# A change to a kernel

A Trainium2 kernel in raw Bass. Each change is traced through the code before it is run; then its result is given, and at the end why.

## The inputs

From the reference program:

~~~python
kernel_name = 'mk_cond_seq_d1_seqx_r2_8a3083'
~~~

The reference program's inputs, by name, type and shape:

~~~text
x: float32 [2, 2048, 512]
cond_1024: float32 [2, 512]
L0_cond_g1: float32 [512]
L0_cond_g2: float32 [512]
L0_cond_w_qkv: float32 [512, 1536]
L0_cond_b_qkv: float32 [1536]
L0_cond_w_ao: float32 [512, 512]
L0_cond_b_ao: float32 [512]
L0_cond_w_fc: float32 [512, 4096]
L0_cond_b_fc: float32 [4096]
L0_cond_w_fo: float32 [2048, 512]
L0_cond_b_fo: float32 [512]
L0_cond_w_t1: float32 [512, 1024]
L0_cond_b_t1: float32 [1024]
L0_cond_w_t2: float32 [512, 2048]
L0_cond_b_t2: float32 [2048]
~~~

## The kernel

This version passes the check below. Parts that the changes do not touch are left out, as marked.

~~~python
from contextlib import ExitStack
import concourse.bass as bass
from concourse import mybir
F32 = mybir.dt.float32
F32R = mybir.dt.float32r
ALU = mybir.AluOpType
ACT = mybir.ActivationFunctionType
AX = mybir.AxisListType
NB, T, D, H = 2, 2048, 512, 16
HD = D // H
F = 4 * D
P = 128
KT = D // P
TB = 512
SUB = TB // P
NJ = T // TB
GH = P // HD
NG = NB * H // GH
NK = T // P
UNITS = NG * NJ
# ... lines 21 to 25 left out
def f32(ap):
    return ap.bitcast(F32)
# ... lines 28 to 30 left out
    def sb(self, name, shape, dt=F32):
        return self.stack.enter_context(self.nc.sbuf_tensor(f"{self.stage}_{name}", shape, dt))
    def ps(self, name, banks):
        return self.stack.enter_context(self.nc.psum_tensor(f"{self.stage}_{name}", [P, banks, 512], F32))
    def sem(self, name):
        return self.stack.enter_context(self.nc.semaphore(f"{self.stage}_{name}"))
# ... lines 37 to 47 left out
def stage_p(nc, io, keep):
    with ExitStack() as stack:
# ... lines 50 to 59 left out
        rows_in, wt1_in, wt2_in, bc_in = m.sem("rows_in"), m.sem("wt1_in"), m.sem("wt2_in"), m.sem("bc_in")
        w_in = [m.sem(f"w_in{k}") for k in range(KT)]
        ident_done, rowsT, chan_ready, t1_done = m.sem("ident_done"), m.sem("rowsT"), m.sem("chan_ready"), m.sem("t1_done")
        own, hb_ready, gate_ready, zt_ready, t2_done = m.sem("own"), m.sem("hb_ready"), m.sem("gate_ready"), m.sem("zt_ready"), m.sem("t2_done")
        hi_done, later_in = m.sem("hi_done"), m.sem("later_in")
        chan, cond_ab, ident, ones = keep["chan"], keep["cond_ab"], keep["ident"], keep["ones"]
# ... lines 66 to 68 left out
        def _(sp):
            for name, at, n in (("b_t1", C_BT1, 8), ("b_t2", C_BT2, 16), ("g1", C_G1, 4), ("g2", C_G2, 4),
                                ("b_fc", C_BFC, 32)):
                sp.dma_start(rows[at:at + n, :], io[name].rearrange("(m p) -> m p", p=P)).then_inc(rows_in, 16)
            sp.dma_start(rows[C_BQK:C_BQK + 8, :],
                         io["b_qkv"][0:2 * D].rearrange("(m p) -> m p", p=P)).then_inc(rows_in, 16)
            sp.dma_start(rows[C_COND:C_COND + 8, :],
                         io["cond"].rearrange("b (k p) -> (b k) p", p=P)).then_inc(rows_in, 16)
            sp.dma_start(wt1[:], io["w_t1"].rearrange("(k p) n -> p k n", p=P)).then_inc(wt1_in, 16)
            sp.dma_start(wt2[:], io["w_t2"].rearrange("(k p) n -> p k n", p=P)).then_inc(wt2_in, 16)
            sp.dma_start(keep["x"][:], io["x"][0, 0:TB].rearrange("(s p) c -> p s c", p=P)).then_inc(later_in, 16)
            sp.dma_start(keep["w_ao"][:], io["w_ao"].rearrange("(k p) n -> p k n", p=P)).then_inc(later_in, 16)
            sp.wait_ge(later_in, 32)
        @block.scalar
# ... lines 83 to 95 stand in the diff
            pool.wait_ge(ident_done, 1)
            pool.affine_select(out=ident[:], in_=ident[:], compare_op=ALU.not_equal, fill=1.0, base=0,
                               pattern=[[-1, P]], channel_multiplier=1).then_inc(ident_done, 1)
            pool.memset(ones[:], 1.0).then_inc(ident_done, 1)
        @block.tensor
        def _(pe):
            pe.wait_ge(ident_done, 3)
            pe.wait_ge(rows_in, 7 * 16)
            pe.transpose(ps[:, 0, 0:C_ALL], rows[:], ident[0:C_ALL, 0:C_ALL]).then_inc(rowsT, 1)
# ... lines 105 to 107 left out
            for n in range(2 * KT):
                for k in range(KT):
                    last = pe.matmul(ps[:, 1, NB * n:NB * n + NB], wt1[:, k, n * P:(n + 1) * P], cond[:, k, :],
# ... lines 111 to 114 left out
            for n in range(4 * KT):
                for k in range(KT):
                    last = pe.matmul(ps[:, 0, 256 + NB * n:256 + NB * n + NB], wt2[:, k, n * P:(n + 1) * P],
# ... lines 118 to 150 left out
def stage_a(nc, io, keep, scratch):
    with ExitStack() as stack:
        m = Memory(nc, stack, "a")
        chan, cond_ab, ident = keep["chan"], keep["cond_ab"], keep["ident"]
        w_hi, w_lo, cos, sin, bv = keep["w_hi"], keep["w_lo"], keep["cos"], keep["sin"], keep["bv"]
# ... lines 156 to 159 left out
        h_hi = [m.sb(f"h_hi{s}", [P, KT, TB], F32R) for s in range(2)]
        h_lo = [m.sb(f"h_lo{s}", [P, KT, TB], F32R) for s in range(2)]
# ... lines 162 to 176 left out
        xv = io["x"].rearrange("b (j s p) c -> b j p s c", j=NJ, s=SUB)
        vv = scratch["v"].rearrange("(b g) p (j s) c -> b j s p g c", b=NB, j=NJ)
        block = stack.enter_context(nc.Block())
        def run(eng, body):
            with eng.Fori(0, NJ - 1) as it:
                for s in range(2):
                    body(it, s, True)
            for s in range(2):
                body(NJ - 1, s, s == 0)
# ... lines 186 to 193 left out
            def body(it, s, more):
                blk = 2 * it + s
                for t in range(NT):
                    tile = NT * blk + t
                    sp.wait_ge(hi_ready, tile + 1)
                    sp.dma_start(scratch["qk_hi"][t // KT, s * KT + t % KT, :, bass.ds(it * TB, TB)], f32(q_hi[:, t % 2, :])).then_inc(stored[t % 2], 16)
                    sp.wait_ge(lo_ready, tile + 1 + 2)
                    sp.dma_start(scratch["qk_lo"][t // KT, s * KT + t % KT, :, bass.ds(it * TB, TB)], f32(q_lo[:, t % 2, :])).then_inc(stored[t % 2], 16)
                if more and not (isinstance(it, int) and s == 0):
                    sp.wait_ge(xn_done, SUB * (blk + 2))
                    sp.dma_start(x[:], xv[s, it + 1]).then_inc(x_in, 16)
                for i in range(SUB):
                    sp.wait_ge(v_ready, SUB * blk + i + 1 + 2)
                    sp.dma_start(vv[s, it, i], vsb[:, i % 2, :].rearrange("p (g c) -> p g c", g=KT)).then_inc(v_stored[i % 2], 16)
# ... lines 208 to 225 left out
            def normalise(n):
                act.wait_ge(rstd_ready, n + 1)
                for i in range(SUB):
                    act.activation(xn[:, i, :], x[:, i, :], ACT.Copy, scale=y[:, i:i + 1]).then_inc(xn_done, 1)
# ... lines 230 to 272 left out
            def body(it, s, more):
                for t in range(NT):
                    tile = NT * (2 * it + s) + t
                    pool.wait_ge(q_ready, tile + 1 + 4)
                    pool.wait_ge(lo_ready, tile + 1)
                    pool.nop(nofuse=True)
                    pool.tensor_tensor(qc[:, t % 2, :], q[:, t % 2, :], cos[:, bass.ds(it * TB, TB)], ALU.mult).then_inc(qc_ready, 1)
# ... lines 280 to 345 left out
        def _(pe):
            pe.sem_inc(v_ps, 4)
            def transposes(n, lo, hi, first=False):
                pe.wait_ge(xn_done, SUB * (n + 1))
                for c in range(lo, hi):
                    if not (first and c < 2):
                        pe.wait_ge(hf_ready, KT * n + c + 1)
                    for i in range(SUB):
                        last = pe.transpose(ps_t[:, c % 2, i * P:(i + 1) * P], xn[:, i, c * P:(c + 1) * P], ident[:])
                    last.then_inc(xT_done, 1)
            transposes(0, 0, KT, first=True)
            def body(it, s, more):
                blk = 2 * it + s
                pe.wait_ge(h_ready, KT * (blk + 1) + 2)
                for t in range(NT):
                    pe.wait_ge(q_ready, NT * blk + t + 1)
                    n = 0
                    for k in range(KT):
                        for w, h in ((w_hi, h_hi), (w_hi, h_lo), (w_lo, h_hi)):
                            last = pe.matmul(ps_qk[:, t % 4, :], w[:, k, t * P:(t + 1) * P], h[s][:, k, :],
# ... lines 366 to 368 left out
                if more:
                    transposes(blk + 1, 0, 2)
                for i in range(SUB):
                    if i == 2 and more:
# ... lines 373 to 375 left out
                    for k in range(KT):
                        for w, h in ((w_hi, h_hi), (w_lo, h_hi), (w_hi, h_lo)):
                            last = pe.matmul(ps_v[:, i % 2, :], h[s][:, k, i * P:(i + 1) * P], w[:, k, 2 * D:3 * D],
                                             start=n == 0, stop=n == 3 * KT - 1)
# ... lines 380 to 389 stand in the diff
    with ExitStack() as stack:
        m = Memory(nc, stack, "b")
        ident, ones = keep["ident"], keep["ones"]
        KR, QR = 3 * HD, 3 * HD + 2
        ks = [m.sb(f"ks{i}", [QR, GH, T], F32R) for i in range(2)]
        qs = [m.sb(f"qs{i}", [QR, GH, TB], F32R) for i in range(4)]
# ... lines 396 to 426 stand in the diff
        qk_lo = scratch["qk_lo"].rearrange("k g (h d) n -> k g d h n", h=GH)
        block = stack.enter_context(nc.Block())
        def run(eng, body):
            with eng.Fori(0, UNITS // 8) as pair:
                for j in range(8):
# ... lines 432 to 441 stand in the diff
                    sp.dma_start(f32(qs[i][r * HD:(r + 1) * HD, :, :]), src[0, G, :, :, c * TB:(c + 1) * TB]).then_inc(q_in[i], 16)
            def load_maxima(n, i, qslot):
                for row, (src, ready, credit) in enumerate(((m_hi, mhi_ready, 0), (m_lo, mlo_ready, 1))):
                    sp.wait_ge(ready, n + 1 + credit)
                    sp.dma_start(scratch["m"][i, row].rearrange("(r p) -> r p", p=P), f32(src[:])).then_inc(m_out, 16)
# ... lines 447 to 468 stand in the diff
            load_queries(0, 1, 1)
            load_maxima(0, 0, 0)
# ... lines 471 to 486 stand in the diff
            sp.wait_ge(k_in[0], 48 * (NG // 2 + 1))
            sp.wait_ge(v_in[0], 16 * (NG // 2 + 1))
# ... lines 489 to 511 stand in the diff
                    for h in range(GH):
                        i = GH * kt + h
                        act.wait_ge(st_done, STEPS * (u + 1) + i + 1)
                        act.activation(pt[:, kt % RING, h, :], ps_s[:, i % LEAD, :], ACT.Exp,
# ... lines 516 to 552 stand in the diff
                    dve.wait_ge(max_ps, ITEMS * n + i + 1)
                    dve.tensor_reduce(mpart[slot][:, i // 4, i % 4:i % 4 + 1], ps_m[:, i % EARLY, :], AX.X, ALU.max).then_inc(max_done, 1)
            def finish_max(n, slot):
                dve.wait_ge(max_done, ITEMS * (n + 2))
# ... lines 557 to 579 stand in the diff
                    if kt == TURN:
# ... lines 581 to 600 stand in the diff
            pe.sem_inc(d_ps, 1)
            pe.sem_inc(st_done, STEPS)
            def maxima(n, kslot, qslot, lo, hi):
# ... lines 604 to 644 stand in the diff
                scores(0, 0, 0, h)
            def body(u, pair, j):
                kslot, qslot = j // 4 % 2, j % 4
                nj = j + 1
                nk, nq = nj // 4 % 2, nj % 4
                at = AHEAD
                for kt in range(NK):
                    i = GH * kt + LEAD
# ... lines 653 to 659 stand in the diff
                            if i < STEPS:
                                scores(u, kslot, qslot, i)
# ... lines 662 to 683 stand in the diff
                            pe.wait_ge(v_in[kslot], 16 * (pair + 1))
                    pe.wait_ge(p_ready, STEPS * (u + 1) + GH * (kt + 1))
# ... lines 686 to 706 stand in the diff
        xn = m.sb("xn", [P, SUB, D])
        junk = m.sb("junk", [P, SUB, D])
        ss, ms, root, y, e = (m.sb(n, [P, SUB]) for n in ("ss", "ms", "root", "rstd", "newton"))
        hf = m.sb("hf", [P, 2, TB])
# ... lines 711 to 746 stand in the diff
            for s in range(2):
                body(NJ - 1, s, False)
            sp.wait_ge(y0_stored, 16 * (2 * NJ + 1))
# ... lines 750 to 772 stand in the diff
                    last = act.activation(junk[:, i, :], x2[:, i, :], ACT.Square, accum_out=ss[:, i:i + 1])
                last.then_inc(ss_done, 1)
                act.wait_ge(ms_ready, blk + 1)
                act.activation(root[:], ms[:], ACT.Sqrt).then_inc(sqrt_done, 1)
                act.wait_ge(rstd_ready, blk + 1)
                act.wait_ge(xT_done, KT * (blk + 1))
                for i in range(SUB):
                    act.activation(xn[:, i, :], x2[:, i, :], ACT.Copy, scale=y[:, i:i + 1]).then_inc(xn_done, 1)
                for c in range(KT):
                    item = KT * blk + c
                    act.wait_ge(hf_ready, item + 1 + KT)
                    act.wait_ge(h_stored[c % 2], 32 * (2 * blk + c // 2 + 1))
                    act.activation(h_hi[:, c % 2, :], hf[:, c % 2, :], ACT.Copy).then_inc(hhi_done, 1)
                    act.wait_ge(hhi_done, item + 1 + 2)
# ... lines 787 to 793 stand in the diff
        def _(dve):
            dve.sem_inc(hf_ready, KT)
            dve.sem_inc(h_ready, 2)
            dve.sem_inc(x2_ready, 2 * SUB)
            dve.tensor_copy(w_hi[:], w_raw[:]).then_inc(whi_done, 1)
            dve.wait_ge(whi_done, 1)
            dve.tensor_tensor(w_lo[:], w_raw[:], f32(w_hi[:]), ALU.subtract).then_inc(w_ready, 1)
            def residual(it, s):
# ... lines 802 to 808 stand in the diff
                    dve.tensor_tensor(x2[:, i, :], ps_y[:, i, :], x[s][:, i, :], ALU.add).then_inc(x2_ready, 1)
            def body(it, s, more):
                blk = 2 * it + s
                dve.wait_ge(ss_done, blk + 1)
                dve.tensor_scalar(ms[:], ss[:], 1.0 / D, EPS, ALU.mult, ALU.add).then_inc(ms_ready, 1)
                rms_newton(dve, ms, root, y, e, sqrt_done, blk + 1, own, 4 * blk, rstd_ready)
                if more:
                    residual(it + s, 1 - s)
                for c in range(KT + 1):
                    item = KT * blk + c
                    if c < KT:
# ... lines 820 to 822 left out
                        dve.tensor_scalar(hf[:, c % 2, :], ps_t[:, c, :], cond_ab[:, s, A2, c:c + 1],
                                          cond_ab[:, s, B2, c:c + 1], ALU.mult, ALU.add).then_inc(hf_ready, 1)
                    if c:
                        dve.wait_ge(hhi_done, item + 2)
                        dve.tensor_tensor(h_lo[:, (c - 1) % 2, :], hf[:, (c - 1) % 2, :], f32(h_hi[:, (c - 1) % 2, :]),
                                          ALU.subtract).then_inc(h_ready, 1)
            residual(0, 0)
            with dve.Fori(0, NJ - 1) as it:
                for s in range(2):
                    body(it, s, True)
            for s in range(2):
                body(NJ - 1, s, s == 0)
# ... lines 835 to 844 stand in the diff
                    for k in range(KT):
                        for o, w in ((o_hi, w_hi), (o_hi, w_lo), (o_lo, w_hi)):
                            last = pe.matmul(ps_y[:, i, :], o[s][:, k, i * P:(i + 1) * P], w[:, k, :],
                                             start=n == 0, stop=n == 3 * KT - 1)
                            n += 1
                    last.then_inc(ps_done, 1)
            def body(it, s, more):
                blk = 2 * it + s
                if more:
                    project(it + s, 1 - s)
                pe.wait_ge(xn_done, SUB * (blk + 2))
                for c in range(KT):
                    pe.wait_ge(hf_ready, KT * blk + c + 1)
                    for i in range(SUB):
                        last = pe.transpose(ps_t[:, c, i * P:(i + 1) * P], xn[:, i, c * P:(c + 1) * P], ident[:])
                    last.then_inc(xT_done, 1)
# ... lines 861 to 866 left out
def stage_d(nc, io, keep, scratch, out, half):
    with ExitStack() as stack:
# ... lines 869 to 874 left out
        h_hi = [m.sb(f"h_hi{s}", [P, KT, TB], F32R) for s in range(2)]
        h_lo = [m.sb(f"h_lo{s}", [P, KT, TB], F32R) for s in range(2)]
# ... lines 877 to 881 left out
        (whi_done, w_ready, g_ps, a_ps, sg_ready, uf_ready, uhi_ready, ulo_ready, fo_done, y_done) = (m.sem(n) for n in names)
        w_in, h_in, y_in, y_stored = ([m.sem(f"{n}{s}") for s in range(2)] for n in ("w_in", "h_in", "y_in", "y_stored"))
        w_fc = io["w_fc"].rearrange("(k p) (t f n) -> t f p k n", p=P, t=2, n=P)
        src = scratch[f"y{half}"].rearrange("b (j s p) c -> b j p s c", j=NJ, s=SUB)
        dst = (out if half else scratch["y1"]).rearrange("b (j s p) c -> b j p s c", j=NJ, s=SUB)
# ... lines 887 to 889 left out
        def run(eng, body, split):
            for f in range(2):
                split(f)
            body(0, 0, split)
            body(0, 1, None)
            with eng.Fori(1, NJ) as it:
                for s in range(2):
                    body(it, s, None)
# ... lines 898 to 908 left out
            def body(it, s, more):
                sp.wait_ge(y_done, SUB * (2 * it + s + 1) + SUB)
                sp.dma_start(dst[s, it], y[s][:]).then_inc(y_stored[s], 16)
                if more:
                    load_h(it + 1, s)
                    load_y(it + 1, s)
# ... lines 915 to 942 left out
            def body(it, s, split):
                for f in range(NF):
                    n = NF * (2 * it + s) + f
                    act.wait_ge(g_ps, n + 1)
                    act.wait_ge(uf_ready, n + 1)
                    t = C_BFC + F // P + half * NF + f
                    act.activation(sg[:, f % 2, :], ps_g[:, f % 2, :], ACT.Silu, bias=chan[:, t:t + 1]).then_inc(sg_ready, 1)
                    act.wait_ge(uf_ready, n + 1 + 2)
                    act.wait_ge(fo_done, n + 1)
                    act.activation(u_hi[:, f % 2, :], uf[:, f % 2, :], ACT.Copy).then_inc(uhi_ready, 1)
                    if split and f + 2 < NF:
                        split(f + 2)
# ... lines 955 to 985 left out
        def _(pe):
            pe.sem_inc(fo_done, 2)
            def hidden(it, s, f):
# ... lines 989 to 992 left out
                for t, ps, free, done in ((GATE, ps_g, sg_ready, g_ps), (VALUE, ps_a, uf_ready, a_ps)):
                    pe.wait_ge(free, n + 1)
                    i = 0
                    for k in range(KT):
                        for w, h in ((w1_hi, h_hi), (w1_hi, h_lo), (w1_lo, h_hi)):
                            last = pe.matmul(ps[:, f % 2, :], w[:, f, t, k, :], h[s][:, k, :],
# ... lines 999 to 1001 left out
            def project(it, s, f):
# ... lines 1003 to 1006 left out
                for i in range(SUB):
                    for n, (u, w) in enumerate(((u_hi, w2_hi), (u_hi, w2_lo), (u_lo, w2_hi))):
                        last = pe.matmul(ps_y[:, i, :], u[:, f % 2, i * P:(i + 1) * P], w[:, f, :],
                                         start=f == 0 and n == 0, stop=f == NF - 1 and n == 2)
                last.then_inc(fo_done, 1)
            def body(it, s, more):
                for f in range(NF):
                    if f < NF - 1:
                        hidden(it, s, f + 1)
                    elif more:
                        hidden(it + s, 1 - s, 0)
                    project(it, s, f)
            hidden(0, 0, 0)
            with pe.Fori(0, NJ - 1) as it:
                for s in range(2):
                    body(it, s, True)
            for s in range(2):
# ... lines 1024 to 1038 stand in the diff
            keep |= {"w_hi": m.sb("w_hi", [P, KT, 3 * D], F32R), "w_lo": m.sb("w_lo", [P, KT, 3 * D], F32R),
                     "cos": m.sb("cos", [P, T]), "sin": m.sb("sin", [P, T]), "bv": m.sb("bv", [P, D]),
                     "x": m.sb("x", [P, SUB, D])}
            stage_p(nc, io, keep)
            stage_a(nc, io, keep, scratch)
        nc.disable_value_cache = True
        stage_b(nc, io, keep, scratch)
        nc.disable_value_cache = False
        stage_c(nc, io, keep, scratch)
# ... lines 1048 to 1066 left out
    arrays, io = {}, {}
# ... lines 1068 to 1077 left out
~~~

## The check

Each version is built for the chip and then run in the instruction-level simulator with its race detector on. The run must end, and the outputs must be finite and agree with the reference within bounds. A version can fail by a data race, a semaphore race, a deadlock, NaN or inf, wrong values, a read of memory that it has not written, or a refusal by the build. The simulator fills memory that was never written with NaN and refuses most reads of bytes that still belong to an earlier tile.

## Change 1, to the kernel above

~~~diff
--- before.py
+++ after.py
@@ -83,13 +83,12 @@
         def _(act):
             for k in range(KT):
                 act.dma_start(wraw[:, k, :], io["w_qkv"][k * P:(k + 1) * P, :]).then_inc(w_in[k], 16)
-            for name, dst in (("b_v", keep["bv"]), ("b_ao", keep["bao"]), ("b_fo", keep["bfo"])):
-                act.dma_start(dst[:], io[name].rearrange("(o n) -> o n", o=1).broadcast_to([P, D])).then_inc(bc_in, 16)
+            act.dma_start(keep["bv"][:], io["b_v"].rearrange("(o n) -> o n", o=1).broadcast_to([P, D])).then_inc(bc_in, 16)
             act.dma_start(keep["cos"][:], io["cos"]).then_inc(bc_in, 16)
             act.dma_start(keep["sin"][:], io["sin"]).then_inc(bc_in, 16)
             act.wait_ge(hb_ready, 1)
             act.activation(gate[:], hb[:, KT:2 * KT, :], ACT.Silu).then_inc(gate_ready, 1)
-            act.wait_ge(bc_in, 80)
+            act.wait_ge(bc_in, 48)
         @block.gpsimd
         def _(pool):
             pool.memset(ident[:], 0.0).then_inc(ident_done, 1)
@@ -380,10 +379,9 @@
                             n += 1
                     last.then_inc(v_ps, 1)
             run(pe, body)
-BY_POOL = [0, 1, 2, 4, 5, 7, 8, 10, 11, 13, 14]
-BY_PE = [n for n in range(NK) if n not in BY_POOL]
-assert BY_PE[-1] == NK - 1
-RING = 4
+PAIRS = NK // 2 - 1
+ADDS = PAIRS + 1
+RING = 8
 LEAD = 2
 EARLY = 4
 def stage_b(nc, io, keep, scratch):
@@ -396,31 +394,31 @@
         vg = [m.sb(f"vg{i}", [P, NK, P]) for i in range(2)]
         pt = m.sb("pt", [P, RING, GH, TB])
         acc = [m.sb(f"acc{i}", [P, GH, TB]) for i in range(2)]
-        one_rows = pt[0:2].rearrange("p r h n -> p (r h n)")
-        assert RING * TB == T
+        one_rows = pt[0:2, 0:T // TB].rearrange("p r h n -> p (r h n)")
         mpart = [m.sb(f"mpart{i}", [P, GH * SUB, 4]) for i in range(2)]
         mneg = m.sb("mneg", [P, GH * SUB])
         m_hi = m.sb("m_hi", [GH * SUB, P], F32R)
         m_lo = m.sb("m_lo", [GH * SUB, P], F32R)
-        o_sb, d_sb, r_sb, on = (m.sb(n, [P, TB]) for n in ("o_sb", "d_sb", "r_sb", "on"))
+        o_sb, d_sb = (m.sb(n, [P, TB]) for n in ("o_sb", "d_sb"))
         dcol = m.sb("dcol", [P, GH * TB // P])
-        o_hi, o_lo = m.sb("o_hi", [P, TB], F32R), m.sb("o_lo", [P, TB], F32R)
         ps_s, ps_m, ps_o, ps_d = m.ps("s", LEAD), m.ps("m", EARLY), m.ps("o", 1), m.ps("d", 1)
         k_in, v_in, m_in = ([m.sem(f"{n}{i}") for i in range(2)] for n in ("k_in", "v_in", "m_in"))
         q_in = [m.sem(f"q_in{i}") for i in range(4)]
+        pair_in = [m.sem(f"pair_in{i}") for i in range(2)]
         names = ("ones_in", "st_done", "p_ready", "pv_done", "max_ps", "max_done", "mneg_ready", "mT_ps", "mhi_ready",
-                 "mlo_ready", "o_ps", "o_read", "d_ps", "d_read", "recip", "on_ready", "ohi_ready", "olo_ready", "o_stored",
-                 "pool_added", "ones_ready", "m_out", "d_out", "dcol_in", "r_out", "r_in")
-        (ones_in, st_done, p_ready, pv_done, max_ps, max_done, mneg_ready, mT_ps, mhi_ready, mlo_ready, o_ps, o_read, d_ps, d_read,
-         recip, on_ready, ohi_ready, olo_ready, o_stored, pool_added, ones_ready, m_out, d_out, dcol_in, r_out, r_in) = (m.sem(n) for n in names)
+                 "mlo_ready", "o_init", "o_read", "d_ps", "d_read", "recip", "o_stored", "pool_added", "ones_ready",
+                 "m_out", "d_out", "dcol_in", "r_out")
+        (ones_in, st_done, p_ready, pv_done, max_ps, max_done, mneg_ready, mT_ps, mhi_ready,
+         mlo_ready, o_init, o_read, d_ps, d_read, recip, o_stored, pool_added, ones_ready,
+         m_out, d_out, dcol_in, r_out) = (m.sem(n) for n in names)
         ITEMS = GH * SUB * 4
-        FIVE, FOUR, TURN = "smsdmmmsms", "smsdmmsms", 12
-        ORDER = ([FOUR, FIVE] + [FOUR] * (TURN - 2)) + ["smsdmsmst"] + [FOUR] * (NK - 1 - TURN)
-        PLAN = [o.count("m") for o in ORDER]
-        AHEAD = sum(PLAN[TURN:])
-        assert sum(PLAN) == ITEMS and PLAN[TURN] < EARLY
-        D_PREV, D_ACC = 0, 2
-        NPOOL = len(BY_POOL) - 1
+        ORDER, TURN = "smsmmsms", 10
+        PER = ITEMS // NK
+        AHEAD = PER * (NK - TURN)
+        assert ORDER.count("m") == PER and ORDER.count("s") == GH
+        D_AT = 7
+        def added(u, n):
+            return ADDS * u + ADDS + (n + 3 if n < PAIRS - 1 else 2 + ADDS)
         STEPS = GH * NK
         assert ITEMS == STEPS
         qk_hi = scratch["qk_hi"].rearrange("k g (h d) n -> k g d h n", h=GH)
@@ -432,10 +430,13 @@
                     body(8 * pair + j, pair, j)
         @block.sync
         def _(sp):
-            sp.sem_inc(o_stored, 32)
-            def load_group(G, i):
-                for r, src in enumerate((qk_hi, qk_lo, qk_hi)):
-                    sp.dma_start(f32(ks[i][r * HD:(r + 1) * HD, :, :]), src[1, G]).then_inc(k_in[i], 16)
+            sp.sem_inc(o_stored, 16)
+            sp.sem_inc(d_out, 16)
+            sp.sem_inc(r_out, 16 * GH)
+            def load_keys(G, i, r):
+                src = qk_hi if r != 1 else qk_lo
+                sp.dma_start(f32(ks[i][r * HD:(r + 1) * HD, :, :]), src[1, G]).then_inc(k_in[i], 16)
+            def load_values(G, i):
                 sp.dma_start(vg[i][:], scratch["v"][G]).then_inc(v_in[i], 16)
             def load_queries(G, c, i):
                 for r, src in enumerate((qk_hi, qk_hi, qk_lo)):
@@ -447,22 +448,23 @@
                 sp.wait_ge(m_out, 32 * (n + 1))
                 sp.dma_start(f32(qs[qslot][KR:QR, :, :]).rearrange("r h n -> r (h n)"), scratch["m"][i]).then_inc(m_in[i], 16)
             def store_output(n, G, c):
-                for name, src, ready, credit in (("o_hi", o_hi, ohi_ready, 0), ("o_lo", o_lo, olo_ready, 1)):
-                    sp.wait_ge(ready, n + 1 + credit)
-                    sp.dma_start(scratch[name][G, :, c * TB:(c + 1) * TB], f32(src[:])).then_inc(o_stored, 16)
+                sp.wait_ge(o_read, n + 1)
+                sp.dma_start(scratch["o"][G, :, c * TB:(c + 1) * TB], o_sb[:]).then_inc(o_stored, 16)
             def spread_denominators(n):
-                sp.wait_ge(d_read, n + 1)
-                sp.dma_start(scratch["d"][0], d_sb[0:P:HD, :]).then_inc(d_out, 16)
-                sp.wait_ge(d_out, 16 * (n + 1))
-                sp.dma_start(dcol[:], scratch["d"][0].rearrange("h (r c) -> (h r) c", r=HD)).then_inc(dcol_in, 16)
+                sp.wait_ge(d_read, n + 2)
+                sp.dma_start(scratch["d"], d_sb[0:P:HD, :]).then_inc(d_out, 16)
+                sp.wait_ge(d_out, 16 * (n + 2))
+                sp.wait_ge(r_out, 16 * GH * (n + 1))
+                sp.dma_start(dcol[:], scratch["d"].rearrange("h (r c) -> (h r) c", r=HD)).then_inc(dcol_in, 16)
+            def store_reciprocals(n, G, c):
                 sp.wait_ge(recip, n + 1)
-                sp.dma_start(scratch["d"][1].rearrange("h (r c) -> (h r) c", r=HD), dcol[:]).then_inc(r_out, 16)
-                sp.wait_ge(r_out, 16 * (n + 1))
+                dst = scratch["r"][G, :, c * TB:(c + 1) * TB].rearrange("h (r c) -> h r c", r=HD)
                 for h in range(GH):
-                    sp.dma_start(r_sb[h * HD:(h + 1) * HD, :],
-                                 scratch["d"][1, h:h + 1].broadcast_to([HD, TB])).then_inc(r_in, 16)
+                    sp.dma_start(dst[h], dcol[h * HD:(h + 1) * HD, :]).then_inc(r_out, 16)
             load_queries(0, 0, 0)
-            load_group(0, 0)
+            for r in range(3):
+                load_keys(0, 0, r)
+            load_values(0, 0)
             sp.wait_ge(ones_ready, 1)
             for i in range(2):
                 sp.dma_start(f32(ks[i][KR:QR, :, :]).rearrange("r h n -> r (h n)"), one_rows).then_inc(ones_in, 16)
@@ -471,16 +473,25 @@
             def body(u, pair, j):
                 sp.wait_ge(st_done, STEPS * (u + 1))
                 load_queries((2 * pair + (j + 2) // 4) % NG, (j + 2) % 4, (j + 2) % 4)
+                nG, ni = (2 * pair + j // 4 + 1) % NG, (j // 4 + 1) % 2
                 if j % 4 == 0:
-                    sp.wait_ge(pv_done, NK * u + RING)
-                    load_group((2 * pair + j // 4 + 1) % NG, (j // 4 + 1) % 2)
+                    load_keys(nG, ni, 0)
+                    load_keys(nG, ni, 1)
+                if j % 4 == 1:
+                    load_keys(nG, ni, 2)
+                if j % 4 == 2:
+                    load_values(nG, ni)
+                G, c = (2 * pair + (j + 7) // 4 + NG - 2) % NG, (j + 3) % 4
+                store_output(u, G, c)
                 spread_denominators(u)
-                store_output(u, (2 * pair + (j + 7) // 4 + NG - 2) % NG, (j + 3) % 4)
                 load_maxima(u + 1, (j + 1) % 2, (j + 1) % 4)
+                store_reciprocals(u, G, c)
             run(sp, body)
+            store_output(UNITS, NG - 1, NJ - 1)
             spread_denominators(UNITS)
-            store_output(UNITS, NG - 1, NJ - 1)
-            sp.wait_ge(o_stored, 32 * (UNITS + 2))
+            store_reciprocals(UNITS, NG - 1, NJ - 1)
+            sp.wait_ge(o_stored, 16 * (UNITS + 2))
+            sp.wait_ge(r_out, 16 * GH * (UNITS + 2))
             sp.wait_ge(m_in[0], 16 * (UNITS // 2 + 1))
             for i in range(2):
                 sp.wait_ge(q_in[i], 48 * (UNITS // 4 + 1))
@@ -489,23 +500,24 @@
         @block.scalar
         def _(act):
             act.sem_inc(p_ready, STEPS)
+            act.sem_inc(d_read, 1)
             def read_products(u):
-                act.wait_ge(o_ps, u + 1)
-                act.wait_ge(olo_ready, u + 1)
+                act.wait_ge(pv_done, NK * u + RING - 1)
+                act.wait_ge(o_stored, 16 * (u + 1))
                 act.activation(o_sb[:], ps_o[:, 0, :], ACT.Copy).then_inc(o_read, 1)
             def read_denominators(u):
                 act.wait_ge(d_ps, u + 1 + 1)
+                act.wait_ge(d_out, 16 * (u + 1))
                 act.activation(d_sb[:], ps_d[:, 0, :], ACT.Copy).then_inc(d_read, 1)
-            def round_output(u):
-                act.wait_ge(on_ready, u + 1)
-                act.wait_ge(o_stored, 32 * (u + 1))
-                act.activation(o_hi[:], on[:], ACT.Copy).then_inc(ohi_ready, 1)
             def slot_free(u, kt):
                 act.wait_ge(pv_done, NK * u + kt + 1)
-                old, v = (kt - RING, u + 1) if kt >= RING else (kt - RING + NK, u)
-                if old in BY_POOL:
-                    act.wait_ge(pool_added, NPOOL * v + max(BY_POOL.index(old), 1))
+                old = (kt - RING) % NK
+                if old >= 2:
+                    act.wait_ge(pool_added, added(u if kt >= RING else u - 1, old // 2 - 1))
+                else:
+                    act.wait_ge(pool_added, ADDS * u + ADDS + 1)
             act.wait_ge(ones_ready, 3)
+            act.wait_ge(o_init, 1)
             def body(u, pair, j):
                 for kt in range(NK):
                     slot_free(u, kt)
@@ -516,37 +528,47 @@
                                        scale=SCALE).then_inc(p_ready, 1)
                         if kt == 0 and h == LEAD - 1:
                             read_products(u)
-                    if kt == D_ACC:
+                    if kt == D_AT + 1:
                         read_denominators(u)
-                    if kt == 9:
-                        round_output(u)
             run(act, body)
             read_products(UNITS)
             read_denominators(UNITS)
-            round_output(UNITS)
         @block.gpsimd
         def _(pool):
             pool.memset(one_rows, 1.0).then_inc(ones_ready, 1)
             pool.memset(acc[1][:], 1.0).then_inc(ones_ready, 1)
             pool.wait_ge(ones_in, 32)
-            pool.memset(pt[:, RING - 1, :, :], 1.0).then_inc(ones_ready, 1)
-            pool.sem_inc(pool_added, NPOOL)
+            pool.memset(pt[:, RING - 2:RING, :, :], 1.0).then_inc(ones_ready, 1)
+            pool.wait_ge(ones_ready, 3)
+            pool.dma_start(pt[:, RING - 1, :, :], pt[:, RING - 2, :, :], accum_op=ALU.add).then_inc(pair_in[1], 16)
+            pool.sem_inc(pool_added, ADDS)
+            def first_pair(u, slot):
+                pool.wait_ge(p_ready, STEPS * (u + 1) + GH * 2)
+                pool.wait_ge(d_ps, u + 1)
+                pool.tensor_tensor(acc[slot][:], pt[:, 0, :, :], pt[:, 1, :, :], ALU.add).then_inc(pool_added, 1)
+            def fold_pair(u, j, pair, n):
+                kt = 2 * n + 3
+                pool.wait_ge(pv_done, NK * u + RING - 1 + kt + 1)
+                pool.nop(nofuse=True)
+                pool.dma_start(pt[:, kt % RING, :, :], pt[:, (kt - 1) % RING, :, :], accum_op=ALU.add).then_inc(pair_in[(PAIRS * j + n) % 2], 16)
+            def add_pair(u, j, pair, n, slot):
+                g = PAIRS * j + n
+                pool.wait_ge(pair_in[g % 2], 16 * (PAIRS * 4 * pair + g // 2 + 1 + g % 2))
+                pool.wait_ge(pool_added, added(u, n) - 1)
+                pool.tensor_tensor(acc[slot][:], acc[slot][:], pt[:, (2 * n + 3) % RING, :, :], ALU.add).then_inc(pool_added, 1)
             def body(u, pair, j):
-                sums = acc[j % 2]
-                for n, kt in enumerate(BY_POOL[1:]):
-                    pool.wait_ge(p_ready, STEPS * (u + 1) + GH * (kt + 1))
-                    if n == 0:
-                        pool.wait_ge(d_ps, u + 1)
-                        a = pt[:, BY_POOL[0] % RING, :, :]
-                    else:
-                        pool.wait_ge(pool_added, NPOOL * (u + 1) + n)
-                        a = sums[:]
-                    pool.tensor_tensor(sums[:], a, pt[:, kt % RING, :, :], ALU.add).then_inc(pool_added, 1)
+                first_pair(u, j % 2)
+                add_pair(u - 1, j - 1, pair, PAIRS - 1, (j + 1) % 2)
+                fold_pair(u, j, pair, 0)
+                for n in range(1, PAIRS):
+                    fold_pair(u, j, pair, n)
+                    add_pair(u, j, pair, n - 1, j % 2)
             run(pool, body)
+            pool.sem_inc(pool_added, 1)
+            add_pair(UNITS - 1, 7, UNITS // 8 - 1, PAIRS - 1, 1)
         @block.vector
         def _(dve):
             dve.sem_inc(max_done, ITEMS)
-            dve.sem_inc(olo_ready, 1)
             dve.sem_inc(mlo_ready, 1)
             def maxima(n, slot, lo, hi):
                 for i in range(lo, hi):
@@ -557,23 +579,17 @@
                 dve.tensor_reduce(mneg[:], mpart[slot][:], AX.X, ALU.max, negate=True).then_inc(mneg_ready, 1)
             def split_max(n):
                 dve.wait_ge(mT_ps, n + 1)
-                dve.tensor_copy(m_hi[:], ps_m[0:GH * SUB, EARLY - 1, 0:P]).then_inc(mhi_ready, 1)
+                dve.tensor_copy(m_hi[:], ps_d[0:GH * SUB, 0, 0:P]).then_inc(mhi_ready, 1)
                 dve.wait_ge(mhi_ready, n + 1)
-                dve.tensor_tensor(m_lo[:], ps_m[0:GH * SUB, EARLY - 1, 0:P], f32(m_hi[:]), ALU.subtract).then_inc(mlo_ready, 1)
+                dve.tensor_tensor(m_lo[:], ps_d[0:GH * SUB, 0, 0:P], f32(m_hi[:]), ALU.subtract).then_inc(mlo_ready, 1)
             def invert(u):
                 dve.wait_ge(dcol_in, 16 * (u + 1))
                 dve.reciprocal(dcol[:], dcol[:]).then_inc(recip, 1)
-            def divide(u):
-                dve.wait_ge(r_in, 16 * GH * (u + 1))
-                dve.tensor_tensor(on[:], o_sb[:], r_sb[:], ALU.mult).then_inc(on_ready, 1)
-            def split_output(u):
-                dve.wait_ge(ohi_ready, u + 1)
-                dve.tensor_tensor(o_lo[:], on[:], f32(o_hi[:]), ALU.subtract).then_inc(olo_ready, 1)
             maxima(0, 0, 0, ITEMS)
             finish_max(0, 0)
-            maxima(1, 1, 0, PLAN[TURN])
+            maxima(1, 1, 0, PER)
             split_max(0)
-            maxima(1, 1, PLAN[TURN], AHEAD)
+            maxima(1, 1, PER, AHEAD)
             def body(u, pair, j):
                 at = AHEAD
                 for kt in range(NK):
@@ -581,20 +597,14 @@
                         finish_max(u + 1, (j + 1) % 2)
                         at = 0
                     ahead = 1 if kt < TURN else 2
-                    maxima(u + ahead, (j + ahead) % 2, at, at + PLAN[kt])
-                    at += PLAN[kt]
-                    if kt == TURN:
+                    maxima(u + ahead, (j + ahead) % 2, at, at + PER)
+                    at += PER
+                    if kt == TURN + 1:
                         split_max(u + 1)
-                    if kt == 4:
+                    if kt == NK - 2:
                         invert(u)
-                    if kt == 8:
-                        divide(u)
-                    if kt == 10:
-                        split_output(u)
             run(dve, body)
             invert(UNITS)
-            divide(UNITS)
-            split_output(UNITS)
         @block.tensor
         def _(pe):
             pe.sem_inc(pv_done, RING - 1)
@@ -604,41 +614,36 @@
                 for i in range(lo, hi):
                     h, s, k = i // 16, i // 4 % 4, i % 4
                     pe.wait_ge(max_done, ITEMS * (n + 1) + i + 1 - EARLY)
-                    if i == EARLY - 1:
-                        pe.wait_ge(mlo_ready, n + 1)
                     pe.matmul(ps_m[:, i % EARLY, :], qs[qslot][0:KR, h, s * P:(s + 1) * P],
                               ks[kslot][0:KR, h, k * TB:(k + 1) * TB], start=True, stop=True).then_inc(max_ps, 1)
-            def last_denominators():
-                denominators(pt[:, (NK - 1) % RING, :, :], False, False).then_inc(pv_done, 1)
-            def summed_denominators(u, slot):
-                pe.wait_ge(pool_added, NPOOL * (u + 1))
-                denominators(acc[slot], False, True).then_inc(d_ps, 1)
+            def denominators(u, slot):
+                pe.wait_ge(pool_added, added(u - 1, PAIRS - 1))
+                pe.wait_ge(mlo_ready, u + 2)
+                pe.wait_ge(d_read, u + 1)
+                for h in range(GH):
+                    last = pe.matmul(ps_d[h * HD:(h + 1) * HD, 0, :], ones[:, 0:HD], acc[slot][:, h, :], start=True, stop=True)
+                last.then_inc(d_ps, 1)
             def operands(j, pair):
                 pe.wait_ge(q_in[j % 4], 48 * (2 * pair + j // 4 + 1))
                 pe.wait_ge(k_in[j // 4 % 2], 48 * (pair + j // 8 + 1))
             def turn_max(n):
                 pe.wait_ge(mneg_ready, n + 1)
-                pe.transpose(ps_m[0:GH * SUB, EARLY - 1, 0:P], mneg[:], ident[:]).then_inc(mT_ps, 1)
+                pe.transpose(ps_d[0:GH * SUB, 0, 0:P], mneg[:], ident[:]).then_inc(mT_ps, 1)
             def scores(n, kslot, qslot, i):
                 kt, h = i // GH, i % GH
                 pe.wait_ge(p_ready, STEPS * (n + 1) + i + 1 - LEAD)
                 pe.matmul(ps_s[:, i % LEAD, :], ks[kslot][0:QR, h, kt * P:(kt + 1) * P], qs[qslot][0:QR, h, :],
                           start=True, stop=True).then_inc(st_done, 1)
-            def denominators(src, start, stop):
-                for h in range(GH):
-                    last = pe.matmul(ps_d[h * HD:(h + 1) * HD, 0, :], ones[:, 0:HD], src[:, h, :], start=start, stop=stop)
-                return last
             for i in range(SUB):
                 last = pe.matmul(ps_o[:, 0, i * P:(i + 1) * P], ones[:], ones[:], start=True, stop=True)
-            last.then_inc(o_ps, 1)
+            last.then_inc(o_init, 1)
             operands(0, 0)
             maxima(0, 0, 0, 0, ITEMS)
             operands(1, 0)
-            maxima(1, 0, 1, 0, PLAN[TURN])
+            maxima(1, 0, 1, 0, PER)
             turn_max(0)
-            maxima(1, 0, 1, PLAN[TURN], AHEAD)
+            maxima(1, 0, 1, PER, AHEAD)
             pe.wait_ge(ones_ready, 3)
-            denominators(pt[:, RING - 1, :, :], True, False)
             pe.wait_ge(ones_in, 32)
             pe.wait_ge(m_in[0], 16)
             for h in range(LEAD):
@@ -653,7 +658,7 @@
                     if kt == TURN:
                         operands(j + 2, pair)
                         at = 0
-                    for what in ORDER[kt]:
+                    for what in ORDER:
                         if what == "s":
                             if i == STEPS:
                                 pe.wait_ge(m_in[nj % 2], 16 * (4 * pair + nj // 2 + 1))
@@ -662,22 +667,15 @@
                             else:
                                 scores(u + 1, nk, nq, i - STEPS)
                             i += 1
-                        elif what == "m":
+                        else:
                             if kt < TURN:
                                 maxima(u + 1, nk, nq, at, at + 1)
                             else:
                                 maxima(u + 2, (j + 2) // 4 % 2, (j + 2) % 4, at, at + 1)
                             at += 1
-                        elif what == "t":
-                            turn_max(u + 1)
-                        elif kt == D_PREV:
-                            last_denominators()
-                        elif kt == D_ACC:
-                            summed_denominators(u, (j + 1) % 2)
-                        elif kt - 1 in BY_PE:
-                            if kt - 1 == BY_PE[0]:
-                                pe.wait_ge(d_read, u + 1)
-                            denominators(pt[:, (kt - 1) % RING, :, :], kt - 1 == BY_PE[0], False).then_inc(pv_done, 1)
+                    if kt == TURN:
+                        pe.wait_ge(d_read, u + 2)
+                        turn_max(u + 1)
                     if kt == 0:
                         pe.wait_ge(o_read, u + 1)
                         if j % 4 == 0:
@@ -686,21 +684,22 @@
                     for h in range(GH):
                         last = pe.matmul(ps_o[h * HD:(h + 1) * HD, 0, :], vg[kslot][:, kt, h * HD:(h + 1) * HD],
                                          pt[:, kt % RING, h, :], start=kt == 0, stop=kt == NK - 1)
-                    if kt == NK - 1:
-                        last.then_inc(o_ps, 1)
-                    elif kt not in BY_PE:
-                        last.then_inc(pv_done, 1)
+                    last.then_inc(pv_done, 1)
+                    if kt == D_AT:
+                        denominators(u, (j + 1) % 2)
             run(pe, body)
-            last_denominators()
-            summed_denominators(UNITS, 1)
+            denominators(UNITS, 1)
 def stage_c(nc, io, keep, scratch):
     with ExitStack() as stack:
         m = Memory(nc, stack, "c")
         ident, cond_ab = keep["ident"], keep["cond_ab"]
         w_raw = keep["w_ao"]
+        bao, bfo = m.sb("bao", [P, D]), m.sb("bfo", [P, D])
         w_hi, w_lo = m.sb("w_hi", [P, KT, D], F32R), m.sb("w_lo", [P, KT, D], F32R)
         o_hi = [m.sb(f"o_hi{s}", [P, KT, TB], F32R) for s in range(2)]
         o_lo = [m.sb(f"o_lo{s}", [P, KT, TB], F32R) for s in range(2)]
+        o = [m.sb(f"o{s}", [P, KT, TB]) for s in range(2)]
+        r = [m.sb(f"r{s}", [P, KT, TB]) for s in range(2)]
         x = [m.sb(f"x{s}", [P, SUB, D]) for s in range(2)]
         x2 = m.sb("x2", [P, SUB, D])
         y0 = m.sb("y0", [P, SUB, D])
@@ -711,36 +710,38 @@
         h_hi, h_lo = m.sb("h_hi", [P, 2, TB], F32R), m.sb("h_lo", [P, 2, TB], F32R)
         ps_y, ps_t = m.ps("y", SUB), m.ps("t", KT)
         names = ("whi_done", "w_ready", "ps_done", "x2_ready", "xb_ready", "ss_done", "ms_ready", "sqrt_done",
-                 "own", "rstd_ready", "xn_done", "xT_done", "hf_ready", "hhi_done", "h_ready", "y0_ready", "y0_stored")
+                 "own", "rstd_ready", "xn_done", "xT_done", "hf_ready", "hhi_done", "h_ready", "y0_ready", "y0_stored",
+                 "on_ready", "ohi_ready", "olo_ready", "bias_in")
         (whi_done, w_ready, ps_done, x2_ready, xb_ready, ss_done, ms_ready, sqrt_done, own, rstd_ready, xn_done,
-         xT_done, hf_ready, hhi_done, h_ready, y0_ready, y0_stored) = (m.sem(n) for n in names)
+         xT_done, hf_ready, hhi_done, h_ready, y0_ready, y0_stored, on_ready, ohi_ready, olo_ready, bias_in) = (m.sem(n) for n in names)
         o_in = [m.sem(f"o_in{s}") for s in range(2)]
         x_in = [m.sem(f"x_in{s}") for s in range(2)]
         h_stored = [m.sem(f"h_stored{s}") for s in range(2)]
         xv = io["x"].rearrange("b (j s p) c -> b j p s c", j=NJ, s=SUB)
         yv = scratch["y0"].rearrange("b (j s p) c -> b j p s c", j=NJ, s=SUB)
         block = stack.enter_context(nc.Block())
-        def run(eng, body):
-            with eng.Fori(0, NJ) as it:
-                for s in range(2):
-                    body(it, s)
         @block.sync
         def _(sp):
             sp.sem_inc(y0_stored, 16)
-            def load(it, s):
-                for name, dst in (("o_hi", o_hi), ("o_lo", o_lo)):
-                    src = scratch[name].rearrange("(b g) p n -> b p g n", b=NB)
-                    sp.dma_start(f32(dst[s][:]), src[s, :, :, bass.ds(it * TB, TB)]).then_inc(o_in[s], 16)
-                sp.dma_start(x[s][:], xv[s, it]).then_inc(x_in[s], 16)
+            def load_outputs(it, s):
+                src = scratch["o"].rearrange("(b g) p n -> b p g n", b=NB)
+                sp.dma_start(o[s][:], src[s, :, :, bass.ds(it * TB, TB)]).then_inc(o_in[s], 16)
+                inv = scratch["r"].rearrange("(b g) h n -> b h g n", b=NB)
+                for h in range(GH):
+                    sp.dma_start(r[s][h * HD:(h + 1) * HD, :, :],
+                                 inv[s, h:h + 1, :, bass.ds(it * TB, TB)].broadcast_to([HD, KT, TB])).then_inc(o_in[s], 16)
             def body(it, s, more):
                 blk = 2 * it + s
+                if more:
+                    sp.wait_ge(olo_ready, KT * (blk + 1))
+                    load_outputs(it + 1, s)
                 sp.wait_ge(y0_ready, SUB * (blk + 2))
                 sp.dma_start(yv[s, it], y0[:]).then_inc(y0_stored, 16)
                 if more:
-                    load(it + 1, s)
-            load(0, 0)
-            sp.wait_ge(w_ready, 1)
-            load(0, 1)
+                    sp.dma_start(x[s][:], xv[s, it + 1]).then_inc(x_in[s], 16)
+            for s in range(2):
+                load_outputs(0, s)
+                sp.dma_start(x[s][:], xv[s, 0]).then_inc(x_in[s], 16)
             with sp.Fori(0, NJ - 1) as it:
                 for s in range(2):
                     body(it, s, True)
@@ -750,23 +751,52 @@
         @block.gpsimd
         def _(pool):
             pool.sem_inc(y0_ready, SUB)
-            def body(it, s):
-                blk = 2 * it + s
+            def normalise(it, s):
+                blk = 2 * it + s
+                pool.wait_ge(o_in[s], 16 * (GH + 1) * (it + 1))
+                for k in range(KT):
+                    pool.tensor_tensor(o[s][:, k, :], o[s][:, k, :], r[s][:, k, :], ALU.mult).then_inc(on_ready, 1)
+                for k in range(KT):
+                    pool.wait_ge(ohi_ready, KT * blk + k + 1)
+                    if k == 0:
+                        pool.wait_ge(ps_done, SUB * (blk + 1))
+                    pool.tensor_tensor(o_lo[s][:, k, :], o[s][:, k, :], f32(o_hi[s][:, k, :]), ALU.subtract).then_inc(olo_ready, 1)
+            def add_bias(it, s):
                 pool.wait_ge(x_in[s], 16 * (it + 1))
                 for i in range(SUB):
-                    pool.tensor_tensor(x[s][:, i, :], x[s][:, i, :], keep["bao"][:], ALU.add).then_inc(xb_ready, 1)
+                    pool.tensor_tensor(x[s][:, i, :], x[s][:, i, :], bao[:], ALU.add).then_inc(xb_ready, 1)
+            def body(it, s, more):
+                blk = 2 * it + s
                 pool.wait_ge(x2_ready, SUB * (blk + 1) + 2 * SUB)
                 pool.wait_ge(y0_stored, 16 * (blk + 1))
                 for i in range(SUB):
-                    pool.tensor_tensor(y0[:, i, :], x2[:, i, :], keep["bfo"][:], ALU.add).then_inc(y0_ready, 1)
-            run(pool, body)
+                    pool.tensor_tensor(y0[:, i, :], x2[:, i, :], bfo[:], ALU.add).then_inc(y0_ready, 1)
+                if more:
+                    normalise(it + 1, s)
+                    add_bias(it + 1, s)
+            normalise(0, 0)
+            pool.wait_ge(bias_in, 32)
+            add_bias(0, 0)
+            normalise(0, 1)
+            add_bias(0, 1)
+            with pool.Fori(0, NJ - 1) as it:
+                for s in range(2):
+                    body(it, s, True)
+            for s in range(2):
+                body(NJ - 1, s, False)
         @block.scalar
         def _(act):
             act.sem_inc(hhi_done, 2)
             act.sem_inc(xn_done, SUB)
             for i in range(2):
                 act.sem_inc(h_stored[i], 32)
-            def body(it, s):
+            def round_outputs(it, s):
+                blk = 2 * it + s
+                act.wait_ge(ps_done, SUB * (blk + 1))
+                for k in range(KT):
+                    act.wait_ge(on_ready, KT * blk + k + 1)
+                    act.activation(o_hi[s][:, k, :], o[s][:, k, :], ACT.Copy).then_inc(ohi_ready, 1)
+            def body(it, s, more):
                 blk = 2 * it + s
                 for i in range(SUB):
                     act.wait_ge(x2_ready, SUB * blk + i + 1 + 2 * SUB)
@@ -787,7 +817,17 @@
                     act.dma_start(scratch["h_hi"][s * KT + c, :, bass.ds(it * TB, TB)], f32(h_hi[:, c % 2, :])).then_inc(h_stored[c % 2], 16)
                     act.wait_ge(h_ready, item + 1 + 2)
                     act.dma_start(scratch["h_lo"][s * KT + c, :, bass.ds(it * TB, TB)], f32(h_lo[:, c % 2, :])).then_inc(h_stored[c % 2], 16)
-            run(act, body)
+                if more:
+                    round_outputs(it + 1, s)
+            for name, dst in (("b_ao", bao), ("b_fo", bfo)):
+                act.dma_start(dst[:], io[name].rearrange("(o n) -> o n", o=1).broadcast_to([P, D])).then_inc(bias_in, 16)
+            for s in range(2):
+                round_outputs(0, s)
+            with act.Fori(0, NJ - 1) as it:
+                for s in range(2):
+                    body(it, s, True)
+            for s in range(2):
+                body(NJ - 1, s, False)
             for i in range(2):
                 act.wait_ge(h_stored[i], 32 * (2 * 2 * NJ + 1))
         @block.vector
@@ -802,7 +842,7 @@
                 blk = 2 * it + s
                 dve.wait_ge(xb_ready, SUB * (blk + 1))
                 for i in range(SUB):
-                    dve.wait_ge(ps_done, SUB * blk + i + 1)
+                    dve.wait_ge(ps_done, SUB * blk + i + 1 + 2 * SUB)
                     if i == 0:
                         dve.wait_ge(xn_done, SUB * (blk + 1))
                         dve.wait_ge(y0_ready, SUB * (blk + 1))
@@ -835,10 +875,11 @@
         @block.tensor
         def _(pe):
             pe.sem_inc(xT_done, KT)
+            pe.sem_inc(ps_done, 2 * SUB)
             pe.wait_ge(w_ready, 1)
             def project(it, s):
                 blk = 2 * it + s
-                pe.wait_ge(o_in[s], 32 * (it + 1))
+                pe.wait_ge(olo_ready, KT * (blk + 1))
                 for i in range(SUB):
                     pe.wait_ge(x2_ready, SUB * (blk - 1) + i + 1 + 2 * SUB)
                     n = 0
@@ -1024,15 +1065,14 @@
                 body(NJ - 1, s, s == 0)
 def build(nc, io, out):
     scratch = {}
-    for name, shape in (("qk_hi", (2, NG, P, T)), ("qk_lo", (2, NG, P, T)), ("v", (NG, P, NK, P)), ("o_hi", (NG, P, T)),
-                        ("o_lo", (NG, P, T)), ("h_hi", (NG, P, T)), ("h_lo", (NG, P, T)), ("y0", (NB, T, D)),
-                        ("y1", (NB, T, D)), ("m", (2, 2, GH * TB)), ("d", (2, GH, TB))):
+    for name, shape in (("qk_hi", (2, NG, P, T)), ("qk_lo", (2, NG, P, T)), ("v", (NG, P, NK, P)), ("o", (NG, P, T)),
+                        ("h_hi", (NG, P, T)), ("h_lo", (NG, P, T)), ("y0", (NB, T, D)),
+                        ("y1", (NB, T, D)), ("m", (2, 2, GH * TB)), ("d", (GH, TB)), ("r", (NG, GH, T))):
         scratch[name] = nc.dram_tensor(f"scratch_{name}", shape, F32, kind="Internal").ap()
     with ExitStack() as whole:
         m = Memory(nc, whole, "keep")
         keep = {"chan": m.sb("chan", [P, C_ALL]), "cond_ab": m.sb("cond_ab", [P, NB, 4, KT]),
                 "ident": m.sb("ident", [P, P]), "ones": m.sb("ones", [P, P]),
-                "bao": m.sb("bao", [P, D]), "bfo": m.sb("bfo", [P, D]),
                 "w_ao": m.sb("w_ao", [P, KT, D])}
         with ExitStack() as early:
             m = Memory(nc, early, "early")
~~~

### Trace

1. The hunks, in order.
 - stage_p: `bao`/`bfo` loads removed; `bc_in` wait 80 becomes 48.
 - stage_b constants and buffers: RING 4→8 (`pt` doubles), PAIRS=7, ADDS=8; `r_sb`, `on`, `o_hi`, `o_lo` removed; `pair_in` added; ORDER fixed, TURN=10, D_AT=7.
 - stage_b sync: keys, values, output, `d`, `r` DMAs and their credits.
 - stage_b scalar: slot guards, `o_sb`, `d_sb`. Pool: accumulating DMA plus adds. Vector: `split_max` from `ps_d`, `invert`. Tensor: `ps_d` shared by `denominators` and `turn_max`; `pv_done` on every kt.
 - stage_c: loads `o`, `r`; Pool normalises; scalar rounds; `ps_done` gets credit 8; the biases load here.
 - build: scratch `o`, `r`, `d` reshaped; keep loses `bao`/`bfo`.

2. stage_p: three DMAs remain on `bc_in` (`b_v`, cos, sin): 48 exactly. The biases are refilled in stage_c under `bias_in`.

3. Does stage_b fit? Per partition: ks 65536, qs 32768, vg 16384, pt 8·4·512·4=65536, acc 16384, mpart 512, mneg 64, m_hi/m_lo 1024, o_sb/d_sb 4096, dcol 64: 202368. Keep: chan (80 columns by the loads) 320, cond_ab 128, ident and ones 1024, w_ao 8192: 9664. Sum 212032. The Trainium skill's SBUF page gives 224 less 16 KiB, 212992. It fits by less than 1,000 bytes, provided C_ALL is 80 as the seven row loads indicate. PSUM: 2+4+1+1=8 banks.

4. `one_rows` is `pt[0:2, 0:4]`, 4·4·512=8192=GH·T elements. Pool waits `ones_in` 32 before the third memset, and scalar waits `ones_ready` 3, so no exp overwrites it early.

5. Pool counts. Credit 8; unit u adds 8: first_pair, the last add of u-1, adds n=0..5. So `added(u,0)=8u+11`, `added(u,5)=8u+16`, `added(u,6)=8(u+1)+10`. Unit 0: the last add of "unit -1" waits 9 (credit 8 plus first_pair), giving 10=`added(-1,6)`. Final: 8+256=264, the `sem_inc` makes 265, the wait is `added(31,6)-1`=265, and the add gives 266, which `denominators(32)` wants. The extra inc may precede the add's inc, but 265 needs both.

6. `pair_in`: g=7j+n, 56 folds per pair, 28 per parity. g=-1: `16*(28*pair + -1 + 1 + 1)`=16·(28·pair+1), met by the initial DMA or the previous pair's last odd fold. g=0 wants 16·(28·pair+1); g=1 wants 16·(28·pair+2). Can two folds be in flight on one semaphore? The order is fold g, add g-1, fold g+1, add g, fold g+2; across units, `add_pair(u-1,…,6)` precedes `fold_pair(u,…,0)`. Fold g is waited for before g+2 is issued.

7. Does a fold alter data PE has yet to read? It waits `pv_done` 16u+7+kt+1, where 7 is credit: product kt is done, and kt-1 before it. The skill's DMA page demands that accumulates be kept apart from other accesses of the bytes; the only later accesses are the add (after `pair_in`) and the next exp. The DMA is on the gpsimd queue, as accumulate requires, fp32 to fp32.

8. Scalar's reuse of slots. kt=8 and 9 (old 0, 1): wait `8u+9`, first_pair. kt=10, 11 (old 2, 3): `added(u,0)`. Next unit kt=0: old 8, n=3; kt=6, 7: old 14, 15, n=6, `added(u-1,6)`. Each add follows its fold, so both source and destination slots are free. `pv_done ≥ 16u+kt+1` means product kt-7 done, stricter than the needed kt-8. Unit 0: kt=7 wants product 0, which needs only exp 0. kt=4 wants fold 6 issued, thus product 15 of u-1, which precedes PE's next unit. No cycle.

9. acc: `first_pair(u)` overwrites unit u-2's sums, read by `denominators(u-1)`, whose `d_ps` is u+1 with the credit; it waits exactly that. In unit 0, acc[1]=1+2=3, finite.

10. `ps_d` has three users. `denominators(u)` waits `mlo_ready` u+2 (split_max(u) done) and `d_read` u+1. Scalar waits `d_ps` u+2. `turn_max(u+1)` waits `d_read` u+2, and vector then waits `mT_ps`. The chain is serial, so neither a bank collision nor an accumulation mixture arises; every group has start=True. Final values: mlo 34, d_read 33, d_ps 34, all reachable.

11. Could sync lock the unit? Order: store_output (scalar kt=0), spread (scalar kt=8), load_maxima (vector kt=11), store_reciprocals (vector kt=14). `invert(u)` needs `dcol_in` from spread, earlier on sync. PE first needs the new `m_in` at i=64 in kt=15; that comes from vector kt=11. PE's `d_read` wait at kt=10 needs scalar kt=8, which needs PE kt=7 and 8. All forward.

12. The removed `pv_done` wait before reloading values: vg is now loaded at j%4==2. `st_done ≥ 64(u+1)` shows unit u-1's scores complete; matmuls complete in program order by the TensorE page, so the old group's products, ended at u-3, are done. Keys r=0,1 at j%4==0 overwrite the group whose last scores were in u-1: done. r=2 comes at j%4==1, before `operands(j+2)` at j%4==2. Totals: k_in[0] 48·5, v_in[0] 16·5.

13. `o_sb`, `d_sb`, `dcol`: read_products waits `o_stored` 16(u+1), read_denominators `d_out` 16(u+1), the dcol load `r_out` 64(u+1), each with one round of credit. The next store to scratch d follows `recip`, so the earlier load is finished. End waits 16·34 and 64·34 equal 1+33 rounds. `dst[h]` is [32,16], as is the dcol slice. Unit 0's junk at G=7, c=3 is overwritten by the last unit, after waits.

14. vector and tensor maxima: 24 ahead, then 10·4=40, total 64. ORDER has 4 "s" and 4 "m", so the assert holds.

15. stage_c loads: one `o` and four `r` DMAs give 80 per round, matching `16*(GH+1)*(it+1)`. The `r` source [1,4,512] broadcasts to [32,4,512]. Reload waits `olo_ready` KT(blk+1); that add waited on `ohi_ready`, so scalar's read of `o` is covered too.

16. Operand reuse: scalar and Pool wait `ps_done` 4(blk+1) against credit 8, i.e. projects through blk-2, the last readers of that slot. residual adds 2·SUB. PE waits `olo_ready`, which carries `ohi_ready`. Pool's second read of `o` is behind `ohi_ready`, hence behind its own multiply.

17. Cycle in stage_c? Pool body blk adds y0, then normalises blk+2, waiting on scalar at the end of its body blk. Scalar needs hf and h_lo from vector, whose residual(blk+1) needs y0 of blk (already issued) and bias and olo of blk+1 (the previous Pool body). add_bias(blk+2) needs sync's x load, after y0 of blk. No cycle. Last trips use more=False throughout. Pool's fp32r output for `o_lo` is legal as far as printed; the Trainium skill does not say otherwise.

18. No fault is found. The riskiest new access is the accumulating DMA into `pt`, closed by `pool.wait_ge(pv_done, NK * u + RING - 1 + kt + 1)` before it and `pair_in`/`added` after. The residual risk is the margin of less than 1,000 bytes and builder rules not printed. The forecast is a pass.

Verdict before the run: it passes the check (chance of passing: 83 in 100).

### Result

The version passed the check. It also gave the right result on a Trainium2 chip.

## Why change 1 passed

A near version deadlocked:

~~~text
DeadlockException: Deadlock detected!
simulate(): machine quiescent with 7 timeline(s) still parked — deadlock:
  Core 0: PL waits for an instruction of its own.
  The program has branches, so an instruction said to be still to come may never run.
  Core 0: PL is stuck at I-13411 (TensorTensor, kernel.py:558): b_pool_added (Sem172) is 264 and must be >= 265. PL I-13411 (TensorTensor, kernel.py:558) would add 1, but PL is stuck at it.
  Core 0: DVE is stuck at I-18950 (Reciprocal, kernel.py:586): b_dcol_in (Sem176) is 512 and must be >= 528. SP I-4103 (DMACopy, kernel.py:458) would add 16, but comes 2 instructions after I-4100, where SP is stuck.
[cut]
~~~

From that version to this one:

~~~diff
--- before.py
+++ after.py
@@ -565,4 +565,5 @@
                     add_pair(u, j, pair, n - 1, j % 2)
             run(pool, body)
+            pool.sem_inc(pool_added, 1)
             add_pair(UNITS - 1, 7, UNITS // 8 - 1, PAIRS - 1, 1)
         @block.vector
~~~

The last pair is folded in the loop, but it is added to the sums outside it. In every unit, `first_pair(u, j % 2)` adds 1 before `add_pair(u - 1, ...)`, and `added(u, PAIRS - 1)` = 8u + 18 counts it. After unit 31 no `first_pair` follows. `pool_added` is then 8 + 32·8 = 264, while `add_pair(UNITS - 1, ...)` waits for `added(31, 6) - 1` = 265. `pool.sem_inc(pool_added, 1)` supplies the missing count, the add makes 266, and `denominators(UNITS, 1)` waits for that 266.

The near version differs only by lacking that line. Its message gives exactly this: `b_pool_added` "is 264 and must be >= 265", and the only increment left comes from the waiting instruction itself. DVE at 512 of 528 is the tail: `invert(UNITS)` waits for 16·33, and by the code `denominators(32)`, `read_denominators(32)` and `spread_denominators(32)` stand between. The early arrival of the extra count is harmless, since 265 also needs all 264 earlier ones.

The rule, from code and message: a wait cannot be met by an increment that the waiting instruction would make. The version gave the right result on the chip; the near version on a chip is not run.

The trace in hindsight. The forecast was right. Step 5 decided it: 264 after the loop, 265 by the `sem_inc`, 266 by the add. The near version's message confirms the 264 and the 265 that the wait needs. One number is false, in step 10: "Final values: mlo 34, d_read 33". The credit of 1 and 33 reads (units 0 to 32) bring `d_read` to 34, which `spread_denominators(UNITS)` waits for; 33 is only what `denominators(32)` needs, so the verdict stands. Step 17's "Last trips use more=False throughout" is false as well: it holds for sync, Pool and scalar, but vector's printed last trips in stage_c are `body(NJ - 1, s, s == 0)`. With s = 0 that runs the residual of the last block and nothing beyond it, so no fault follows. What step 15 calls "that add" is an `ALU.subtract`; its ordering argument holds. Step 18 put the risk in the accumulating DMA, while the near version broke at the final count. Step 3 rested on C_ALL, whose line is left out, and inferred 80; the build settles that the space suffices. Step 17 left the fp32r output on Pool open; the run settles that it is accepted.

To carry over. When a pipelined fold moves its last step past a loop, count the semaphore at the tail: each increment that the next trip would have made must be supplied or left out of the wait's formula.
